# A change to a kernel

A Trainium2 kernel in raw Bass. Each change is traced through the code before it is run; then its result is given, and at the end why.

## The inputs

The reference program's inputs, by name, type and shape:

~~~text
x: float32 [32, 32, 512]
ctx_1024: float32 [32, 257, 512]
mask_1x1xSxS2_bk0: bool [1, 1, 32, 257]
L0_xattn_Wq: float32 [512, 512]
L0_xattn_bq: float32 [512]
L0_xattn_Wk: float32 [512, 512]
L0_xattn_bk: float32 [512]
L0_xattn_Wv: float32 [512, 512]
L0_xattn_bv: float32 [512]
L0_attn_u: float32 [512, 16]
L0_attn_v: float32 [512, 16]
L0_attn_decay_logit: float32 [16]
L0_attn_alpha_logit: float32 [16]
L0_attn_k_base_gate_logit: float32 []
L0_attn_k_base_kernel: float32 [4]
L0_attn_proj_w: float32 [512, 512]
L0_attn_proj_b: float32 [512]
L0_attn_norm1_w: float32 [512]
L0_attn_norm2_w: float32 [512]
L0_attn_mlp_w1: float32 [512, 2048]
L0_attn_mlp_b1: float32 [2048]
L0_attn_mlp_w2: float32 [2048, 512]
L0_attn_mlp_b2: float32 [512]
L0_ffn_Wq: float32 [512, 512]
L0_ffn_Wk: float32 [512, 512]
L0_ffn_Wv: float32 [512, 512]
L0_ffn_Wo: float32 [512, 512]
L0_ffn_g1: float32 [512]
L0_ffn_b1: float32 [512]
L0_ffn_g2: float32 [512]
L0_ffn_b2: float32 [512]
L0_ffn_Wg: float32 [512, 8]
L0_ffn_W1: float32 [8, 512, 256]
L0_ffn_W2: float32 [8, 256, 512]
L1_xattn_wq: float32 [512, 512]
L1_xattn_wk: float32 [512, 512]
L1_xattn_wv: float32 [512, 512]
L1_xattn_wo_w: float32 [512, 512]
L1_xattn_wo_b: float32 [512]
L1_attn_Wq: float32 [512, 512]
L1_attn_bq: float32 [512]
L1_attn_Wk: float32 [512, 512]
L1_attn_bk: float32 [512]
L1_attn_Wv: float32 [512, 512]
L1_attn_bv: float32 [512]
L1_attn_Wo: float32 [512, 512]
L1_attn_bo: float32 [512]
L1_attn_J_attn: float32 [16, 32, 32]
L1_attn_lambda_attn: float32 []
L1_ffn_router_w: float32 [512, 8]
L1_ffn_w1: float32 [8, 512, 512]
L1_ffn_w2: float32 [8, 512, 512]
L1_ffn_shared_gate_up: float32 [512, 1024]
L1_ffn_shared_down: float32 [512, 512]
L1_ffn_shared_gate_w: float32 [512, 1]
~~~

## The kernel

This version passes the check below. Parts that the changes do not touch are left out, as marked.

~~~python
from contextlib import ExitStack
import numpy as np
import concourse.bass as bass
from concourse import mybir
ALU = mybir.AluOpType
ACT = mybir.ActivationFunctionType
AX_X = mybir.AxisListType.X
F32 = mybir.dt.float32
F32R = mybir.dt.float32r
U8 = mybir.dt.uint8
U32 = mybir.dt.uint32
I32 = mybir.dt.int32
P = 128
D = 512
C = D // P
BATCH, SEQ = 32, 32
TOK = BATCH * SEQ
T = TOK // P
PB = P // SEQ
G = TOK // 512
TG = T // G
KEYS = 257
KT = 2
HEADS, DK = 16, 32
HG = 4
R = 16
E = 8
NW = 2
NCT, NCK = 7, 5
NC4 = 2
NVR = 2
NR = 2
NCL = (C - 1) * BATCH + P
NTMP = 4
# ... lines 35 to 40 stand in the diff
SCL = {"decay": (0, R), "alpha": (R, R), "gate": (2 * R, 1), "kern": (2 * R + 1, 4), "lam": (2 * R + 5, 1)}
NSCL = 2 * R + 6
SML = {"uv": (0, 2 * R)}
NSML = 2 * R
SPL = {"wg": (0, E), "router": (E, E + 1), "bk0": (2 * E + 1, 1)}
# ... lines 46 to 49 left out
NCON = 7 * P + E * E + PB + 1
def constants():
    con = np.zeros((P, NCON), np.float32)
# ... lines 53 to 59 left out
    con[:, 6 * P:7 * P] = np.where(k > q, -1e30, 0.0)
    e, f = np.meshgrid(np.arange(E), np.arange(E), indexing="ij")
    con[:, 7 * P:7 * P + E * E] = (f < e).astype(np.float32).reshape(1, -1)
    con[:, -1 - PB:-1] = (np.arange(P)[:, None] // SEQ) == np.arange(PB)
    con[:, -1] = np.arange(P) % SEQ
# ... lines 65 to 70 stand in the diff
    con[:, 0:P] = k < m
    con[:, P:2 * P] = 1.0
    con[:, 2 * P:2 * P + T] = P * np.arange(T)
    con[:, 2 * P + T:] = np.arange(NT)
    return con
# ... lines 76 to 91 stand in the diff
class Jobs:
    def __init__(self):
        self.ready, self.bank, self.drain, self.frees, self.last, self.hi = {}, {}, {}, {}, {}, {}
        self.at, self.count, self.owner = 0, {"act": 0, "dve": 0}, [None] * 8
    def add(self, key, drain, banks=1, unit=None, split=False, at=None):
        self.at = self.at + -self.at % banks if at is None else at
        b = self.at % 8
        before = [self.owner[x] for x in range(b, b + banks) if self.owner[x] is not None]
        need = {}
        for k in before:
            eng, n = self.drain[k]
            need[eng] = max(need.get(eng, 0), n)
        self.frees[key] = need
        for x in range(b, b + banks):
            self.owner[x] = key
        self.at = (b + banks) % 8
        self.bank[key] = b
        self.ready[key] = len(self.ready) + 1
        self.count[drain] += 1
        self.drain[key] = (drain, self.count[drain])
        if split:
            assert drain == "dve"
            self.hi[key] = len(self.hi) + 1
        if unit is not None:
            self.last[unit] = self.ready[key]
def plan():
    J = Jobs()
# ... lines 119 to 127 left out
    def features(name, eng, unit, g, split=False):
# ... lines 129 to 135 left out
    def rows(name):
# ... lines 137 to 230 left out
        if t >= 1:
            J.add(("o5", t - 1), "dve", banks=4, split=True)
    turn(lambda t: J.add(("x5", t), "dve", unit="4.o"), "t8", lambda g: features(("sg",), "act", "5.gate", g))
    rows("rrow")
    for m in range(C):
# ... lines 236 to 244 stand in the diff
            J.add(("m1", i), "act", unit=f"6.w1.{i}")
        if i + 1 < NT:
            J.add(("xt", i + 1), "dve", split=True)
        if i >= 1:
# ... lines 249 to 258 stand in the diff
            return stack.enter_context(nc.sbuf_tensor(name, shape, dt))
        def sem(name):
            return stack.enter_context(nc.semaphore(name))
        X = sb("X", [P, T, D])
        H = sb("H", [P, T, D])
        h_at = nc.sbuf_base - 4 * T * D
        pool_area = sb("pool_area", [P, 4 * 4096])
# ... lines 266 to 283 left out
        T1, B1 = (T1h, T1l), (B1h, B1l)
        W = sb("W", [P, NW, C, D])
        SCP = sb("SCP", [P, NTMP, D])
        clh = nc.alloc_sbuf_tensor_at("clh", [P, NCL], F32R, offset=nc.sbuf_base - 4 * 2 * D)
        cll = nc.alloc_sbuf_tensor_at("cll", [P, NCL], F32R, offset=nc.sbuf_base - 4 * D)
        XN = sb("XN", [P, 2, D])
        vec = sb("vec", [P, len(VEC), C])
        row = sb("row", [P, NR, D])
        scl = sb("scl", [P, NSCL])
# ... lines 293 to 298 stand in the diff
        half = sb("half", [P, R])
        bns = sb("bns", [P, 6])
        mv = sb("mv", [P, T, 2])
        ve = sb("ve", [P, T, 3])
        rs = sb("rs", [P, T, 2])
        tiny = sb("tiny", [P, 16, 64])
# ... lines 305 to 309 left out
        idx = sb("idx", [P, TOP, T], U32)
        eid = sb("eid", [1, NT], I32)
        PS = stack.enter_context(nc.psum_tensor("PS", [P, 8, 512], F32))
        def area(first, *shape):
            n = int(np.prod(shape))
            v = pool_area[:, first:first + n]
            names = " ".join("abcd"[:len(shape)])
            return v if len(shape) == 1 else v.rearrange(f"p ({names}) -> p {names}", **{k: s for k, s in zip("abcd", shape)})
        A0, A1, A2, A3 = (area(4096 * i, C, TOK) for i in range(4))
        A2t, A3t = (area(4096 * i, T, D) for i in (2, 3))
        XNf = XN[:, :, :].rearrange("p a b -> p (a b)")
# ... lines 321 to 327 stand in the diff
        dis_ = jb[:, :, :].rearrange("p a b -> p (a b)")[:, 0:NDIS]
        ident = cst[:, 0:P]
        convm = cst[:, CON["shift"][0]:CON["shift"][0] + P]
        def con_(name):
            a, n = CON[name]
            return cst[:, a:a + n]
        def d_(name):
            a, n = DIS[name]
            return dis_[:, a:a + n]
# ... lines 337 to 342 left out
            return scl[:, a:a + n]
        def bc(ap, *shape):
            return ap.to_broadcast(shape)
        ready = sem("ready")
# ... lines 347 to 353 stand in the diff
        sel_ready = sem("sel_ready")
        idx_ready = sem("idx_ready")
        eid_ready = sem("eid_ready")
# ... lines 357 to 364 stand in the diff
        w_split = sem("w_split")
        tmp_ready = sem("tmp_ready")
        high = sem("high")
        row_in = [sem(f"row_in{i}") for i in range(NR)]
# ... lines 369 to 419 left out
        tmps = {}
# ... lines 421 to 425 left out
        y_copied = lambda i: J.drain["m2", i][1]
        def banks(key, n=1):
            b = J.bank[key]
            return PS[:, b, :] if n == 1 else PS[:, b:b + n, :]
# ... lines 430 to 452 left out
        for shape in ([(C, KEYS)] * 2 + [(KT, D)] * 2 + [(C, KT * P)] * NC4 + [(C, KEYS)] * 2 + [(KT, D)] * 2):
# ... lines 454 to 469 left out
        AT = area(2 * 4096, T, P)
        HH = A3t
        def tok(t):
            return slice(t * P, (t + 1) * P)
# ... lines 474 to 492 stand in the diff
        def low_w(u):
            s = slot(u)
            return Wl[:, s, :, :] if s < NW else W6l[:, s - NW, :, :]
        block = stack.enter_context(nc.Block())
        @block.sync
# ... lines 498 to 511 stand in the diff
                    src = experts[bass.ds(e, 1), int(w[1]) - 1].rearrange("e p c d -> (e p) c d")
                sp.dma_start(raw(u), src).then_inc(w_full[slot(u)], 16)
            def load_row(i, before=None):
                if before is not None:
                    sp.wait_ge(bias_added, added[before, T - 1])
                sp.dma_start(row[:, i % NR, :], rows[i:i + 1, :].to_broadcast([P, D])).then_inc(row_in[i % NR], 16)
            sp.dma_start(cst[:, :], con).then_inc(cst_in, 16)
            for t in range(T):
                sp.dma_start(X[:, t, :], x[t]).then_inc(x_in[t], 16)
            sp.dma_start(vec[:, :, :], vecs).then_inc(const_in, 16)
# ... lines 522 to 524 left out
            sp.dma_start(sml[:, :, :], small).then_inc(const_in, 16)
            sp.dma_start(sc[:, 0:NSPLW], small2).then_inc(const_in, 16)
            sp.dma_start(jb[:, :, :], jbd).then_inc(const_in, 16)
            for j in range(PB):
                sp.dma_start(mk8[j * SEQ:(j + 1) * SEQ, :], mask).then_inc(const_in, 16)
            load_row(0)
            load_row(1)
            def load_ct(i):
                if i == CT_EARLY:
                    sp.wait_ge(ready, J.ready["q", G - 1, C - 1])
# ... lines 535 to 540 left out
                sp.dma_start(CT[i % NCT], ctx_t[i]).then_inc(ctx_t_in[i % NCT], 16)
            def load_ck(i):
# ... lines 543 to 548 left out
                sp.dma_start(CK[i % NCK][:, 0:KT, :], ctx[i, 0:KT * P, :].rearrange("(k p) d -> p k d", p=P)).then_inc(ctx_in[i % NCK], 16)
            def load_cl(t):
                if t >= 2:
                    sp.wait_ge(ready, J.ready["u", t - 2])
                sp.dma_start(CL[t % 2], ctx[t * PB:(t + 1) * PB, KT * P, :]).then_inc(cl_in[t % 2], 16)
# ... lines 554 to 574 left out
            sp.wait_ge(dve_drained, J.drain["t6", T - 1][1])
            sp.wait_ge(ready, J.ready["h2", 3, G - 1, C - 1])
            sp.dma_start(ctxl, ctx_last).then_inc(last_in, 16)
            sp.wait_ge(ready, J.ready["o2", 3, T - 1, 1])
            for b in range(BATCH):
                if b >= NC4:
                    sp.wait_ge(ct_split, b - NC4 + 2)
                sp.dma_start(CT4[b % NC4], ctx_t[b, :, :, 0:KT * P]).then_inc(ctx4_in[b % NC4], 16)
                if b == 1:
                    sp.wait_ge(act_drained, J.drain["vl",][1])
# ... lines 585 to 592 left out
                if NC4 <= b < NC4 + NT:
                    sp.dma_start(xs_dram[b - NC4], Z).then_inc(zeroed, 16)
            v = BATCH - 1
            sp.wait_ge(ready, J.ready["o4", v - NVR])
            sp.dma_start(vrow[0:1, v % NVR, :], VL[v:v + 1, :]).then_inc(vrow_in[v % NVR], 16)
            for u in range(28, TILE0):
# ... lines 599 to 632 stand in the diff
        def _(pe):
            def wait_banks(key):
                for eng, n in J.frees[key].items():
                    pe.wait_ge(drained[eng], n)
            def wait_unit(name):
                u = UNIT[name]
                pe.wait_ge(w_split, u + 1)
                return high_w(u), low_w(u)
# ... lines 641 to 654 left out
            def feature_major(name, w, src, g, ms=range(C)):
                for m in ms:
                    wait_banks(name + (g, m))
                    for c in range(C):
                        mm = split_product(banks(name + (g, m)), cut(w, slice(None), c, slice(m * P, (m + 1) * P)),
                                           cut(src, slice(None), c, grp(g)), c == 0, c == C - 1)
                    mm.then_inc(ready, 1)
            def token_major(key, w, src, t, chunks=range(C)):
                wait_banks(key)
                for c in chunks:
                    mm = split_product(banks(key), cut(src, slice(None), c, tok(t)), cut(w, slice(None), c, slice(None)),
                                       c == chunks[0], c == chunks[-1])
                mm.then_inc(ready, 1)
            def turn(product, name, first=None, xn=xn):
# ... lines 669 to 672 left out
                for t in range(T - LAG, T):
                    if t == T - TAIL and first is not None:
                        wait((name, TG - 1))
                        first()
                    transpose_tile(name, t, xn, XNB[name])
                wait((name, T - 1))
# ... lines 679 to 695 left out
            def wait(key):
                pe.wait_ge(*after(key))
# ... lines 698 to 903 left out
            for b in range(BATCH + 1):
# ... lines 905 to 940 left out
                if b >= 1:
                    wait(("l4", v))
                    wait(("v4", v, 1))
# ... lines 944 to 958 left out
            wait(("o4", BATCH - 1))
            turn(lambda t: token_major(("x4", t), wo4, T1, t), "t7", lambda: feature_major(("q5",), wait_unit("4.q"), T1, 0))
            feature_major(("q5",), wait_unit("4.q"), T1, 1)
# ... lines 962 to 964 left out
            wait(("k5", G - 1, C - 1))
            for g in range(G):
                for m in range(C):
                    wait_banks(("qj", g, m))
                    nc.tensor.matmul(banks(("qj", g, m)), jb[:, m, :], A2[:, m, grp(g)], start=True, stop=True).then_inc(ready, 1)
# ... lines 970 to 972 left out
            wait(("v5", T - 1))
            wait(("qj", G - 1, C - 1))
# ... lines 975 to 981 left out
            def out5(t):
                wait(("o5", t))
                token_major(("x5", t), wo5, T1, t)
            turn(out5, "t8", lambda: feature_major(("sg",), wait_unit("5.gate"), T1, 0), lambda t: H[:, t, :])
            per_token_rows("rrow", T1, "router")
# ... lines 987 to 993 stand in the diff
            at = banks(("pos",))[:, 0:T * E]
            n_of = banks(("pos",))[:, T * E:T * E + E]
            sel = tiny[:, 5, :]
            nc.tensor.matmul(at, d_("earlier"), sel, start=True, stop=False)
            for t in range(T - 1):
                nc.tensor.matmul(at[:, (t + 1) * E:].rearrange("p (t e) -> p t e", e=E), d_("ones"),
                                 bc(sel[:, t * E:(t + 1) * E].unsqueeze(1), P, T - 1 - t, E), start=False, stop=t == T - 2)
# ... lines 1001 to 1009 stand in the diff
                    mm = nc.tensor.transpose(banks(key)[:, c * P:(c + 1) * P], src[:, c * P:(c + 1) * P], ident)
                mm.then_inc(ready, 1)
            def tile_product(key, unit, pair, i):
                w = wait_unit(unit)
# ... lines 1014 to 1018 left out
            def transpose_in(i):
                pe.wait_ge(xs_in[i % NXS], 16 * (i // NXS + 1))
                transpose_rows(("xt", i), XS[:, i % NXS, :])
            transpose_in(0)
            for i in range(NT + 1):
                if i < NT:
                    wait(("xt", i))
                    tile_product(("m1", i), f"6.w1.{i}", (XTh, XTl), i)
                if i + 1 < NT:
                    transpose_in(i + 1)
                if i >= 1:
                    wait(("mt", i - 1))
                    tile_product(("m2", i - 1), f"6.w2.{i - 1}", (HTh, HTl), i - 1)
# ... lines 1032 to 1041 stand in the diff
            def step(ins):
                own[0] += 1
                ins.then_inc(act_step, 1)
# ... lines 1045 to 1051 stand in the diff
                    act.wait_ge(ready, J.last["5.up"])
                nc.scalar.copy(high_w(u), raw(u)).then_inc(w_high, 1)
            def next_after(name):
                split_high(UNIT[name] + NW)
            def drain_features(name, dst, scale=1.0, groups=range(G)):
                for g in groups:
                    for m in range(C):
                        act.wait_ge(ready, J.ready[name + (g, m)])
                        nc.scalar.activation(dst[:, m, grp(g)], banks(name + (g, m)), ACT.Copy, scale=scale).then_inc(act_drained, 1)
            def drain_rows(name, n):
                for g in range(G):
                    act.wait_ge(ready, J.ready[name, g])
                    nc.scalar.copy(XNf[0:n, grp(g)], banks((name, g))[0:n, :]).then_inc(act_drained, 1)
            def high_transposes(name, t, high_part=T1h):
                act.wait_ge(ready, J.ready[name, t])
                nc.scalar.copy(high_part[:, :, tok(t)], banks((name, t)).rearrange("p (c n) -> p c n", c=C)).then_inc(high, 1)
            def high_scaled(name, t, dst, w, b, before):
                act.wait_ge(ready, J.ready[name, t])
                free = before if t < NTMP else (name, t - NTMP)
                if free is not None:
                    act.wait_ge(dve_drained, J.drain[free][1])
                for c in range(C):
                    step(nc.scalar.activation(SCP[:, t % NTMP, c * P:(c + 1) * P], banks((name, t))[:, c * P:(c + 1) * P], ACT.Identity,
                                              scale=w[:, c:c + 1], bias=0.0 if b is None else b[:, c:c + 1]))
                act.wait_ge(act_step, own[0])
                nc.scalar.copy(dst[:, :, tok(t)], SCP[:, t % NTMP, :].rearrange("p (c n) -> p c n", c=C)).then_inc(high, 1)
            def high_of_tmp(key, i, dst):
                act.wait_ge(tmp_ready, tmps[key])
                nc.scalar.copy(dst, SCP[:, i % NTMP, :].rearrange("p (c n) -> p c n", c=C) if len(dst.shape) == 3 else SCP[:, i % NTMP, :]).then_inc(high, 1)
            def high_after_func(name, func, bias, groups=range(G)):
                keys = [name + (g, m) for g in groups for m in range(C)]
                for i in range(len(keys) + 1):
                    if i < len(keys):
# ... lines 1085 to 1087 left out
                        if n >= NTMP:
                            act.wait_ge(dve_drained, J.drain[ring[n - NTMP]][1])
# ... lines 1090 to 1092 left out
                    if i >= 1:
# ... lines 1094 to 1096 left out
                        nc.scalar.copy(B1h[:, key[-1], grp(key[-2])], SCP[:, n % NTMP, :]).then_inc(high, 1)
                    before = mine
            def high_values(name, v):
                act.wait_ge(ready, J.ready[name, v])
                src = banks((name, v), 4)[:, :, 0:P].rearrange("p j (h q) -> p j h q", h=C)
# ... lines 1102 to 1120 left out
            for t in range(T + 1):
                if t < T:
                    act.wait_ge(bias_ready, soft["s", t])
                    nc.scalar.activation(P1[:, t % 2, :], banks(("s", t))[:, 0:KEYS], ACT.Exp, bias=tiny[:, 2 + t % 2, 0:1],
                                         scale=float(D) ** -0.5, accum_out=tiny[:, 4 + t % 2, 0:1]).then_inc(act_drained, 1)
# ... lines 1126 to 1166 left out
            for t in range(T + 1):
                if t < T:
# ... lines 1169 to 1172 left out
                    nc.scalar.activation(SCP[:, t % 2, :].rearrange("p (l n) -> p l n", l=HG), bk[:, :, 0:P], ACT.Copy,
                                         scale=float(DK) ** -0.5).then_inc(act_drained, 1)
# ... lines 1175 to 1249 left out
            def drain_tanh(n, b, dst, th, g):
                for m in range(C):
                    act.wait_ge(ready, J.ready[n, g, m])
                    step(nc.scalar.activation(dst[:, m, grp(g)], banks((n, g, m)), ACT.Identity, bias=v_(b)[:, m:m + 1]))
                    nc.scalar.activation(th[:, m, grp(g)], banks((n, g, m)), ACT.Tanh, bias=v_(b)[:, m:m + 1]).then_inc(act_drained, 1)
# ... lines 1255 to 1262 left out
            act.wait_ge(zeroed, 16 * NT)
# ... lines 1264 to 1267 left out
            for g in range(G):
                for m in range(C):
                    act.wait_ge(ready, J.ready["qj", g, m])
                    nc.scalar.activation(QJ[:, m, grp(g)], banks(("qj", g, m)), ACT.Copy, scale=tiny[:, 11, 0:1]).then_inc(act_drained, 1)
            next_after("4.v")
            for t in range(T + 1):
                if t < T:
                    act.wait_ge(bias_ready, soft["s5", t])
                    nc.scalar.activation(SCP[:, t % 2, :], SCP[:, t % 2, :], ACT.Exp).then_inc(exp_ready, 1)
# ... lines 1277 to 1280 left out
            def gate_silu(g, ms=range(C)):
                for m in ms:
                    act.wait_ge(ready, J.ready["sg", g, m])
                    nc.scalar.activation(A2[:, m, grp(g)], banks(("sg", g, m)), ACT.Silu).then_inc(act_drained, 1)
            gate_silu(0)
            for t in range(T - TAIL, T):
# ... lines 1287 to 1317 stand in the diff
        @block.gpsimd
        def _(pool):
            def power(name, n=1):
                for t in range(T):
                    pool.wait_ge(base_ready, powers[name, t])
                    nc.gpsimd.tensor_tensor(rs[:, t, 0:n], ve[:, t, 0:n], half[:, 0:n], ALU.pow).then_inc(power_ready, 1)
            def add_row(name, dst, reader, first):
                i = ROW.index(name)
                pool.wait_ge(row_in[i % NR], 16 * (i // NR + 1))
                for t in range(T):
                    pool.wait_ge(reader, first + t + 1)
                    nc.gpsimd.tensor_tensor(dst[:, t, :], dst[:, t, :], r_(name), ALU.add).then_inc(bias_added, 1)
# ... lines 1330 to 1348 left out
            pool.wait_ge(zeroed, 16 * NT)
            pool.wait_ge(idx_ready, 1)
            rows_in = xs_dram.rearrange("i p d -> (i p) d")
            for t in range(T):
# ... lines 1353 to 1366 stand in the diff
            def link(ins):
                steps[0] += 1
                ins.then_inc(dve_step, 1)
                dve.wait_ge(dve_step, steps[0])
# ... lines 1371 to 1387 left out
            def norm(name, job, src, t):
# ... lines 1389 to 1391 left out
                xt = XN[:, t % 2, :]
                if name == "n8":
                    nc.vector.tensor_scalar(H[:, t, :], X[:, t, :], mv[:, t, 0:1], rs[:, t, 0:1],
                                            ALU.subtract, ALU.mult).then_inc(xn_ready, 1)
                elif name == "n3":
                    nc.vector.tensor_scalar(xt, H[:, t, :], rs[:, t, 0:1], None, ALU.mult).then_inc(xn_ready, 1)
                elif name == "n2":
                    link(nc.vector.tensor_scalar(H[:, t, :], X[:, t, :], mv[:, t, 0:1], rs[:, t, 0:1], ALU.subtract, ALU.mult))
                    nc.vector.tensor_scalar(HH[:, t, :], H[:, t, :], rs[:, t, 1:2], None, ALU.mult).then_inc(qk_scaled, 1)
                elif name == "n4":
                    link(nc.vector.tensor_scalar(H[:, t, :], X[:, t, :], mv[:, t, 0:1], rs[:, t, 0:1], ALU.subtract, ALU.mult))
                    nc.vector.tensor_scalar(xt, H[:, t, :], rs[:, t, 1:2], None, ALU.mult).then_inc(xn_ready, 1)
                else:
                    nc.vector.tensor_scalar(xt, src[:, t, :], mv[:, t, 0:1], rs[:, t, 0:1],
                                            ALU.subtract, ALU.mult).then_inc(xn_ready, 1)
            def turn(drain_product, name, job, src, drain_tile, first=None):
# ... lines 1408 to 1423 left out
            def split_low(u):
                if u >= len(UNITS):
                    return
                dve.wait_ge(w_high, u + 1)
                nc.vector.tensor_tensor(low_w(u), raw(u), high_w(u).bitcast(F32), ALU.subtract).then_inc(w_split, 1)
            def next_after(name):
                split_low(UNIT[name] + NW)
            def low(key, pair, at, src=None, bias=None):
                dve.wait_ge(high, J.hi[key])
                hi, lo = pair[0][at], pair[1][at]
                src = banks(key) if src is None else src
                if len(hi.shape) == 3:
                    src = src.rearrange("p (c n) -> p c n", c=C)
# ... lines 1437 to 1448 left out
            def low_values(name, v):
                dve.wait_ge(high, J.hi[name, v])
                src = banks((name, v), 4)[:, :, 0:P].rearrange("p j (h q) -> p j h q", h=C)
# ... lines 1452 to 1499 left out
            link(nc.vector.tensor_scalar(dec[:, 2, :], dec[:, 1, :], con_("pos"), None, ALU.mult))
# ... lines 1501 to 1627 left out
            def route(name, cols, renorm):
# ... lines 1629 to 1632 left out
                src = banks((name,))[:, 0:T * cols].rearrange("p (t e) -> p t e", e=cols)
# ... lines 1634 to 1646 left out
                link(nc.vector.tensor_tensor(rank_in[:, 1, :, :], rank_in[:, 1, :, :], bc(con_("before").unsqueeze(1), P, T, E * E), ALU.mult))
# ... lines 1648 to 1662 left out
            def weighted(key, t, e):
                dve.wait_ge(ready, J.ready[key])
                nc.vector.scalar_tensor_tensor(X[:, t, :], banks(key), cw[:, t, e:e + 1], X[:, t, :],
                                               ALU.mult, ALU.add).then_inc(dve_drained, 1)
# ... lines 1667 to 1702 left out
            for b in range(BATCH):
# ... lines 1704 to 1712 left out
                nc.vector.tensor_tensor(S, banks(("s4", b), 4)[:, :, 0:KEYS], bc(mk[:, :].unsqueeze(1), P, C, KEYS), ALU.mult).then_inc(dve_drained, 1)
                dve.wait_ge(dve_drained, J.drain["s4", b][1])
# ... lines 1715 to 1721 left out
                nc.vector.tensor_tensor(S, S, bc(tiny[:, 1, 8:8 + C].unsqueeze(2), P, C, KEYS), ALU.mult).then_inc(prob_ready, 1)
# ... lines 1723 to 1727 left out
            turn(out4_drain, "n7", "t7", X, lambda t: low_transposes("t7", t))
# ... lines 1729 to 1732 left out
            for t in range(T):
                dve.wait_ge(ready, J.ready["v5", t])
                nc.vector.tensor_tensor(A2t[:, t, :], banks(("v5", t)), bias, ALU.add).then_inc(dve_drained, 1)
            next_after("4.v")
            for t in range(T):
                dve.wait_ge(ready, J.ready["s5", t])
                bk = banks(("s5", t), 4)
                nc.vector.scalar_tensor_tensor(SCP[:, t % 2, :].rearrange("p (l n) -> p l n", l=HG), bk[:, :, 0:P], float(DK) ** -0.5,
                                               bc(con_("causal").unsqueeze(1), P, HG, P), ALU.mult, ALU.add).then_inc(dve_drained, 1)
                dve.wait_ge(dve_drained, J.drain["s5", t][1])
# ... lines 1743 to 1750 left out
            turn(out5_drain, "n8", "t8", X, lambda t: low_transposes("t8", t))
            next_after("4.o")
            route("r6", E + 1, False)
            te = lambda row: tiny[:, row, :].rearrange("p (t e) -> p t e", e=E)
# ... lines 1755 to 1761 stand in the diff
            n_of = banks(("pos",))[:, T * E:T * E + E]
            link(nc.vector.tensor_tensor(over, bc(n_of.unsqueeze(2), P, E, T), bc(d_("full").unsqueeze(1), P, E, T), ALU.is_gt))
            link(nc.vector.reduce_sum(tiles, over, AX_X))
            link(nc.vector.tensor_tensor(over, bc(tiles.unsqueeze(1), P, E, E),
                                         con_("before").rearrange("p (e f) -> p e f", f=E), ALU.mult))
            link(nc.vector.reduce_sum(first_tile, over, AX_X))
            nc.vector.scalar_tensor_tensor(place, bc(first_tile.unsqueeze(1), P, T, E), float(P), at,
                                           ALU.mult, ALU.add).then_inc(dve_drained, 1)
            dve.wait_ge(dve_drained, J.drain["pos",][1])
            link(nc.vector.scalar_tensor_tensor(place, place, 1.0, sel, ALU.add, ALU.mult))
            step(nc.vector.reduce_max(last_slot, place, AX_X))
            link(nc.vector.reduce_sum(both, place, AX_X))
            step(nc.vector.tensor_tensor(first_slot, both, last_slot, ALU.subtract))
# ... lines 1775 to 1790 stand in the diff
            for g in range(G):
                for m in range(C):
                    i = g * C + m
                    dve.wait_ge(act_drained, J.drain["sg", g, m][1])
                    dve.wait_ge(ready, J.ready["su", g, m])
                    nc.vector.tensor_tensor(SCP[:, i % NTMP, :], banks(("su", g, m)), A2[:, m, grp(g)], ALU.mult).then_inc(tmp_ready, 1)
                    if i:
# ... lines 1798 to 1808 stand in the diff
                if i >= 1:
                    split_low(TILE0 + 2 * i + 3)
# ... lines 1811 to 1824 stand in the diff
    A = {k: np.asarray(v) for k, v in inp.items()}
    def unit(w):
        return w.reshape(C, P, D).transpose(1, 0, 2)
    mats = [A["L0_xattn_Wq"].T, A["L0_xattn_Wk"], A["L0_xattn_Wv"].T, A["L0_attn_proj_w"].T]
# ... lines 1829 to 1839 left out
    units = np.ascontiguousarray(np.stack([unit(m) for m in mats]))
# ... lines 1841 to 1843 left out
    vecs = np.ascontiguousarray(np.stack(vs).reshape(len(VEC), C, P).transpose(2, 0, 1))
    rows = np.stack([A["L0_xattn_bv"], A["L0_attn_proj_b"], A["L0_attn_mlp_b2"], A["L1_xattn_wo_b"], A["L1_attn_bv"], A["L1_attn_bo"]])
# ... lines 1846 to 1850 left out
    small = np.ascontiguousarray(sm.reshape(C, P, NSML).transpose(1, 0, 2))
    jbd = np.zeros((P, C, P), np.float32)
# ... lines 1853 to 1855 left out
    ctx = A["ctx_1024"]
    arrays = {
        "x_dram": np.ascontiguousarray(A["x"].reshape(T, P, D)),
        "ctx_dram": np.ascontiguousarray(ctx),
        "ctx_t_dram": np.pad(ctx.transpose(0, 2, 1).reshape(BATCH, C, P, KEYS).transpose(0, 2, 1, 3), ((0, 0), (0, 0), (0, 0), (0, 1))),
        "ctx_last_dram": np.ascontiguousarray(ctx[:, KEYS - 1, :].reshape(BATCH, C, P).transpose(2, 1, 0)),
        "mask_dram": np.ascontiguousarray(A["mask_1x1xSxS2_bk0"].reshape(SEQ, KEYS)),
# ... lines 1863 to 1873 stand in the diff
    return r.results[0]["out_dram"].reshape(BATCH, SEQ, D)
~~~

## The check

Each version is built for the chip and then run in the instruction-level simulator with its race detector on. The run must end, and the outputs must be finite and agree with the reference within bounds. A version can fail by a data race, a semaphore race, a deadlock, NaN or inf, wrong values, a read of memory that it has not written, or a refusal by the build. The simulator fills memory that was never written with NaN and refuses most reads of bytes that still belong to an earlier tile. The race detector takes semaphore waits and drains, with what follows from them, as order. Queue order serves between TensorE's matmuls and transposes, except in the row-tile case below; on another engine it does not order a compute instruction's write after an earlier compute instruction's read, whatever the distance. It also counts as data races, when nothing orders them, two engines on one PSUM bank and 32-partition quadrant, reads included; two matmuls from different row tiles of one tiling mode into one bank and quadrant; and two Pool instructions in which different Q7 cores both read or both write the same 16 partitions, the cores being counted from each operand's start partition. A wait on an engine's compute instruction covers its earlier compute instructions. Most reads of SBUF or PSUM bytes last written under another tensor's name are refused, padding included.

## Change 1, to the kernel above

~~~diff
--- before.py
+++ after.py
@@ -35,6 +35,7 @@
 TOP = 2
 NT = (TOK * TOP + E * (P - 1)) // P
 NW6 = 4
+NRAW = 5
 NXS, NHS, NYS = 3, 2, 3
 VEC = ["bq0", "norm1", "norm2", "mb10", "mb11", "mb12", "mb13", "g1", "b1", "g2", "b2", "bq5", "bk5"]
 ROW = ["bv0", "proj_b", "mb2", "wo_b", "bv5", "bo5"]
@@ -65,6 +66,13 @@
     return con
 DIS = {"earlier": (0, P), "ones": (P, P), "full": (2 * P, T), "tile": (2 * P + T, NT)}
 NDIS = 2 * P + T + NT
+def dispatch_rows():
+    con = np.zeros((P, TOP * T + NT, 2), np.uint32)
+    for k in range(TOP):
+        for t in range(T):
+            con[:, k * T + t, 0] = k * TOK + t * P + np.arange(P)
+    con[:, TOP * T:, 0] = (TOP * TOK + np.arange(P))[:, None]
+    return con.reshape(P, -1)
 def dispatch_constants():
     con = np.zeros((P, NDIS), np.float32)
     k, m = np.meshgrid(np.arange(P), np.arange(P), indexing="ij")
@@ -76,16 +84,15 @@
 UNITS = (["0.wq", "0.wk", "0.wv", "1.proj"] + [f"1.w{i}.{b}" for b in range(4) for i in (1, 2)]
          + ["2.q", "2.k", "2.v", "2.o"] + [f"2.w{i}.{b}" for b in range(4) for i in (1, 2)]
          + ["3.q", "3.k", "3.v", "3.o", "4.q", "4.k", "4.v", "4.o"]
-         + ["5.gate", "5.up"])
+         + ["5.gate", "5.up", "5.down"])
 TILE0 = len(UNITS)
 def tile_order():
     order = [("w1", 0)]
     for i in range(1, NT):
         order += [("w1", i), ("w2", i - 1)]
     return order + [("w2", NT - 1)]
-UNITS += [f"6.{w}.{i}" for w, i in tile_order()] + ["5.down"]
-DOWN_ROW = TILE0
-EXPERT_ROW = TILE0 + 1
+UNITS += [f"6.{w}.{i}" for w, i in tile_order()] + ["5.down.again"]
+EXPERT_ROW = TILE0
 UNIT = {name: i for i, name in enumerate(UNITS)}
 LAG = 3
 TAIL = 2
@@ -236,9 +243,12 @@
         J.add(("sg", 1, m), "act", unit="5.gate")
         if m == 0:
             J.add(("r6",), "dve")
-    J.add(("pos",), "dve")
+        if m == 2:
+            J.add(("pos",), "dve")
     for g in range(G):
         features(("su",), "dve", "5.up", g, True)
+    for t in range(TG):
+        J.add(("os", t), "dve", unit="5.down")
     J.add(("xt", 0), "dve", split=True)
     for i in range(NT + 1):
         if i < NT:
@@ -249,10 +259,10 @@
             J.add(("m2", i - 1), "act", unit=f"6.w2.{i - 1}")
         if i < NT:
             J.add(("mt", i), "dve", split=True)
-    for t in range(T):
-        J.add(("os", t), "dve", unit="5.down")
+    for t in range(TG, T):
+        J.add(("os", t), "dve", unit="5.down.again")
     return J
-def build(nc, x, ctx, ctx_t, ctx_last, mask, units, vecs, rows, scalars, small, small2, jbd, con, dis, xs_dram, ys_dram, out):
+def build(nc, x, ctx, ctx_t, ctx_last, mask, units, vecs, rows, scalars, small, small2, jbd, con, dis, meta, xs_dram, yt_dram, meta_dram, out):
     J = plan()
     with ExitStack() as stack:
         def sb(name, shape, dt=F32):
@@ -293,6 +303,11 @@
         sml = sb("sml", [P, C, NSML])
         cst = sb("cst", [P, NCON])
         jb = sb("jb", [P, C, P])
+        rest_at = nc.sbuf_base - 4 * C * P + 4 * (NDIS + -NDIS % 8)
+        idx2 = nc.alloc_sbuf_tensor_at("idx2", [P, TOP, T], U32, offset=rest_at)
+        whose = nc.alloc_sbuf_tensor_at("whose", [P, TOP, T, 2], U32, offset=rest_at + 4 * TOP * T)
+        of_slot = nc.alloc_sbuf_tensor_at("of_slot", [P, NT, 2], U32, offset=rest_at + 4 * 3 * TOP * T)
+        assert NDIS + 8 + 3 * TOP * T + 2 * NT <= C * P
         mk8 = sb("mk8", [P, KEYS], U8)
         mk = sb("mk", [P, KEYS])
         nm = sb("nm", [P, KEYS])
@@ -321,7 +336,8 @@
         Hf = H[:, :, :].rearrange("p a b -> p (a b)")
         QJ = Hf.rearrange("p (c t) -> p c t", c=C)
         rank_in = area(3 * 4096, 2, T, E * E)
-        W6 = area(2 * 4096, NW6 - NW, C, D)
+        W6 = area(2 * 4096, 2, C, D)
+        W6s = SCP[:, :, :]
         XS = A3t[:, 0:NXS, :]
         HS = A3t[:, NXS:NXS + NHS, :]
         YS = A3t[:, NXS + NHS:NXS + NHS + NYS, :]
@@ -347,7 +363,15 @@
         act_drained = sem("act_drained")
         dve_drained = sem("dve_drained")
         drained = {"act": act_drained, "dve": dve_drained}
-        w_full = [sem(f"w_full{i}") for i in range(NW6)]
+        w_full = [sem(f"w_full{i}") for i in range(NRAW)]
+        whose_in = sem("whose_in")
+        whose_ready = sem("whose_ready")
+        meta_in = sem("meta_in")
+        meta_zeroed = sem("meta_zeroed")
+        meta_scattered = sem("meta_scattered")
+        of_slot_in = sem("of_slot_in")
+        y_in = [sem(f"y_in{i}") for i in range(T // 2)]
+        x_done = sem("x_done")
         zero_made = sem("zero_made")
         zeroed = sem("zeroed")
         dis_in = sem("dis_in")
@@ -357,8 +381,6 @@
         scattered = sem("scattered")
         xs_in = [sem(f"xs_in{i}") for i in range(NXS)]
         ys_out = [sem(f"ys_out{i}") for i in range(NYS)]
-        gathered = [sem(f"gathered{i}") for i in range(T)]
-        gather_used = sem("gather_used")
         small_high = sem("small_high")
         small_split = sem("small_split")
         w_high = sem("w_high")
@@ -474,19 +496,18 @@
         def grp(g):
             return slice(g * 512, (g + 1) * 512)
         def slot(u):
-            return u % NW if u < TILE0 else (u - TILE0) % NW6
+            return u % NW if u < TILE0 else (u - TILE0 + 1) % NW6
+        def raw_slot(u):
+            return u % NW if u < TILE0 else (u - TILE0 + 1) % NRAW
+        def earlier(u, place):
+            return max((v for v in range(u) if place(v) == place(u)), default=None)
         def fills(u):
-            if u < TILE0:
-                return u // NW + 1
-            k = u - TILE0
-            return k // NW6 + 1 + (TILE0 // NW if k % NW6 < NW else 0)
+            return sum(raw_slot(v) == raw_slot(u) for v in range(u + 1))
         def before_in_slot(u):
-            if u < TILE0 + NW:
-                return u - NW if u >= NW else None
-            return u - NW6 if u >= TILE0 + NW6 else None
+            return earlier(u, slot)
         def raw(u):
-            s = slot(u)
-            return W[:, s, :, :] if s < NW else W6[:, s - NW, :, :]
+            s = raw_slot(u)
+            return W[:, s, :, :] if s < NW else W6[:, s - NW, :, :] if s < NRAW - 1 else W6s
         def high_w(u):
             s = slot(u)
             return Wh[:, s, :, :] if s < NW else W6h[:, s - NW, :, :]
@@ -498,14 +519,14 @@
         def _(sp):
             experts = units[EXPERT_ROW:EXPERT_ROW + 2 * E].rearrange("(e w) p c d -> e w p c d", w=2)
             def load_unit(u):
-                if before_in_slot(u) is not None:
-                    sp.wait_ge(w_split, before_in_slot(u) + 1)
+                if earlier(u, raw_slot) is not None:
+                    sp.wait_ge(w_split, earlier(u, raw_slot) + 1)
                 elif u >= TILE0:
-                    sp.wait_ge(tmp_ready, tmps["su", G - 1, C - 1])
+                    sp.wait_ge(dve_drained, J.drain["su", G - 1, C - 1][1])
                 if u < TILE0:
                     src = units[u]
-                elif UNITS[u] == "5.down":
-                    src = units[DOWN_ROW]
+                elif UNITS[u] == "5.down.again":
+                    src = units[UNIT["5.down"]]
                 else:
                     _, w, i = UNITS[u].split(".")
                     e = sp.value_load(eid[0:1, int(i):int(i) + 1], min_val=0, max_val=E - 1)
@@ -599,34 +620,25 @@
                 load_unit(u)
                 if u == 29:
                     load_row(5, "wo_b")
-            sp.wait_ge(ready, J.ready["qj", G - 1, C - 1])
-            sp.dma_start(dis_, dis).then_inc(dis_in, 16)
-            def load_tile(i):
-                if i < NT:
-                    if i >= NXS:
-                        sp.wait_ge(ready, J.ready["xt", i - NXS])
-                    sp.dma_start(XS[:, i % NXS, :], xs_dram[i]).then_inc(xs_in[i % NXS], 16)
-            def store_tile(i):
-                sp.wait_ge(act_drained, y_copied(i))
-                sp.dma_start(ys_dram[i], YS[:, i % NYS, :]).then_inc(ys_out[i % NYS], 16)
+                if u == TILE0 - 2:
+                    sp.wait_ge(ready, J.ready["qj", G - 1, C - 1])
+                    sp.dma_start(dis_, dis).then_inc(dis_in, 16)
+                    sp.dma_start(whose[:, :, :, :], meta[:, 0:TOP * T * 2].rearrange("p (k t n) -> p k t n", k=TOP, n=2)).then_inc(whose_in, 16)
+                    sp.dma_start(of_slot[:, :, :], meta[:, TOP * T * 2:].rearrange("p (i n) -> p i n", n=2)).then_inc(meta_in, 16)
+                    sp.wait_ge(meta_in, 16)
+                    sp.dma_start(meta_dram.rearrange("p (i n) -> p i n", n=2), of_slot[:, :, :]).then_inc(meta_zeroed, 16)
             sp.wait_ge(eid_ready, 1)
-            for k in range(NW6):
-                load_unit(TILE0 + k)
-            sp.wait_ge(scattered, 16 * TOP * T)
-            for i in range(NXS):
-                load_tile(i)
-            for k in range(NW6, 2 * NW6):
-                load_unit(TILE0 + k)
-            for i in range(NT + 1):
-                if i >= 1:
-                    load_tile(i + NXS - 1)
-                    if TILE0 + 2 * i + 7 < len(UNITS):
-                        load_unit(TILE0 + 2 * i + 7)
-                    store_tile(i - 1)
-                if TILE0 + 2 * i + 8 < len(UNITS):
-                    load_unit(TILE0 + 2 * i + 8)
-            for t in range(T):
-                sp.wait_ge(dve_drained, J.drain["os", t][1])
+            for u in range(TILE0, len(UNITS)):
+                load_unit(u)
+            for n in range(NYS):
+                sp.wait_ge(ys_out[n], 16 * len(range(n, NT, NYS)))
+            sp.wait_ge(w_split, len(UNITS))
+            for t in range(0, T, 2):
+                for k, dst in enumerate((H, A2t)):
+                    src = yt_dram[k * TOK + t * P:k * TOK + (t + 2) * P, :].rearrange("(t p) d -> p t d", p=P)
+                    sp.dma_start(dst[:, t:t + 2, :], src).then_inc(y_in[t // 2], 16)
+            for t in range(T):
+                sp.wait_ge(x_done, TOP * (t + 1))
                 sp.dma_start(out[t], X[:, t, :]).then_inc(stored, 16)
             sp.wait_ge(stored, 16 * T)
         @block.tensor
@@ -987,7 +999,7 @@
             w = wait_unit("5.gate")
             feature_major(("sg",), w, T1, 1, [0])
             per_token("r6", "rrow", E + 1)
-            feature_major(("sg",), w, T1, 1, range(1, C))
+            feature_major(("sg",), w, T1, 1, [1, 2])
             pe.wait_ge(sel_ready, 1)
             pe.wait_ge(dis_in, 16)
             wait_banks(("pos",))
@@ -1001,9 +1013,16 @@
             for t in range(T):
                 mm = nc.tensor.matmul(n_of, d_("ones"), sel[:, t * E:(t + 1) * E], start=t == 0, stop=t == T - 1)
             mm.then_inc(ready, 1)
+            feature_major(("sg",), w, T1, 1, [3])
             w = wait_unit("5.up")
             for g in range(G):
                 feature_major(("su",), w, T1, g)
+            def shared_out(unit, tokens):
+                w = wait_unit(unit)
+                for t in tokens:
+                    wait(("su", t // TG, C - 1))
+                    token_major(("os", t), w, B1, t)
+            shared_out("5.down", range(TG))
             def transpose_rows(key, src):
                 wait_banks(key)
                 for c in range(C):
@@ -1032,10 +1051,7 @@
                 if i < NT:
                     wait(("m1", i))
                     transpose_rows(("mt", i), HS[:, i % NHS, :])
-            w = wait_unit("5.down")
-            for t in range(T):
-                wait(("su", t // TG, C - 1))
-                token_major(("os", t), w, B1, t)
+            shared_out("5.down.again", range(TG, T))
         @block.scalar
         def _(act):
             own = [0]
@@ -1045,7 +1061,7 @@
             def split_high(u):
                 if u >= len(UNITS):
                     return
-                act.wait_ge(w_full[slot(u)], 16 * fills(u))
+                act.wait_ge(w_full[raw_slot(u)], 16 * fills(u))
                 if before_in_slot(u) is not None:
                     act.wait_ge(ready, J.last[UNITS[before_in_slot(u)]])
                 elif u >= TILE0:
@@ -1287,31 +1303,46 @@
                 high_transposes("t8", t)
             next_after("4.o")
             drain_rows("rrow", E + 1)
-            gate_silu(1)
+            gate_silu(1, [0])
             act.wait_ge(bias_ready, soft["r6"])
             nc.scalar.activation(tiny[:, 6, :], tiny[:, 6, :], ACT.Exp).then_inc(exp_ready, 1)
             nc.scalar.activation(tiny[:, 12, 0:T], tiny[:, 12, 0:T], ACT.Exp, scale=-1.0).then_inc(exp_ready, 1)
+            gate_silu(1, range(1, C))
+            next_after("5.gate")
             for g in range(G):
                 for m in range(C):
                     high_of_tmp(("su", g, m), g * C + m, B1h[:, m, grp(g)])
-            for k in range(NW6):
+            def load_tile(i):
+                if i < NT:
+                    nc.scalar.dma_start(XS[:, i % NXS, :], xs_dram[i]).then_inc(xs_in[i % NXS], 16)
+            act.wait_ge(scattered, 16 * TOP * T)
+            for i in range(NXS):
+                load_tile(i)
+            for k in range(2):
                 split_high(TILE0 + k)
             def high_tile(key, dst, i):
                 act.wait_ge(ready, J.ready[key])
                 nc.scalar.copy(dst[:, i % 2, :], banks(key)).then_inc(high, 1)
             high_tile(("xt", 0), XTh, 0)
+            load_tile(NXS)
+            for k in range(2, NW6):
+                split_high(TILE0 + k)
             for i in range(NT + 1):
                 if i < NT:
                     act.wait_ge(ready, J.ready["m1", i])
                     nc.scalar.activation(HS[:, i % NHS, :], banks(("m1", i)), ACT.Silu).then_inc(act_drained, 1)
                 if i + 1 < NT:
                     high_tile(("xt", i + 1), XTh, i + 1)
+                    load_tile(i + 1 + NXS)
                 if i >= 1:
                     split_high(TILE0 + 2 * i + 3)
                     act.wait_ge(ready, J.ready["m2", i - 1])
                     if i - 1 >= NYS:
                         act.wait_ge(ys_out[(i - 1) % NYS], 16 * ((i - 1) // NYS))
-                    nc.scalar.copy(YS[:, (i - 1) % NYS, :], banks(("m2", i - 1))).then_inc(act_drained, 1)
+                    elif i == 1:
+                        act.wait_ge(of_slot_in, 16)
+                    nc.scalar.activation(YS[:, (i - 1) % NYS, :], banks(("m2", i - 1)), ACT.Copy,
+                                         scale=of_slot[:, i - 1, 1:2].bitcast(F32)).then_inc(act_drained, 1)
                 if i < NT:
                     high_tile(("mt", i), HTh, i)
                     split_high(TILE0 + 2 * i + 4)
@@ -1353,14 +1384,20 @@
                 for k in range(TOP):
                     nc.gpsimd.indirect_dma_start(rows_in, bass.IndirectOffsetOnAxis(idx[:, k, t:t + 1], 0),
                                                  H[:, t, :], None).then_inc(scattered, 16)
-            rows_out = ys_dram.rearrange("i p d -> (i p) d")
-            for n in range(NYS):
-                pool.wait_ge(ys_out[n], 16 * len(range(n, NT, NYS)))
-            for n in range(TOP * T):
-                if n >= T:
-                    pool.wait_ge(gather_used, n - T + 1)
-                nc.gpsimd.indirect_dma_start(H[:, n % T, :], None, rows_out,
-                                             bass.IndirectOffsetOnAxis(idx[:, n % TOP, n // TOP:n // TOP + 1], 0)).then_inc(gathered[n % T], 16)
+            slots = meta_dram.rearrange("p (i n) -> (p i) n", n=2)
+            pool.wait_ge(meta_zeroed, 16)
+            pool.wait_ge(whose_ready, 1)
+            for t in range(T):
+                for k in range(TOP):
+                    nc.gpsimd.indirect_dma_start(slots, bass.IndirectOffsetOnAxis(idx2[:, k, t:t + 1], 0),
+                                                 whose[:, k, t, :], None).then_inc(meta_scattered, 16)
+            pool.wait_ge(meta_scattered, 16 * TOP * T)
+            nc.gpsimd.dma_start(of_slot[:, :, :], meta_dram.rearrange("p (i n) -> p i n", n=2)).then_inc(of_slot_in, 16)
+            pool.wait_ge(of_slot_in, 16)
+            for i in range(NT):
+                pool.wait_ge(act_drained, y_copied(i))
+                nc.gpsimd.indirect_dma_start(yt_dram, bass.IndirectOffsetOnAxis(of_slot[:, i, 0:1], 0),
+                                             YS[:, i % NYS, :], None).then_inc(ys_out[i % NYS], 16)
         @block.vector
         def _(dve):
             steps = [0]
@@ -1755,7 +1792,7 @@
             sel, place, over, one = te(5), te(2), te(3), te(7)
             tiles, first_tile, end_tile = (tiny[:, 4, i * E:(i + 1) * E] for i in range(3))
             last_slot, both, first_slot = (tiny[:, 8, i * T:(i + 1) * T] for i in range(3))
-            slot_w = [tiny[:, 9, k * T:(k + 1) * T] for k in range(TOP)]
+            part_of, cell = tiny[:, 9, 0:TOP * T], tiny[:, 10, 0:TOP * T]
             dve.wait_ge(dis_in, 16)
             dve.wait_ge(ready, J.ready["pos",])
             at = banks(("pos",))[:, 0:T * E].rearrange("p (t e) -> p t e", e=E)
@@ -1775,16 +1812,27 @@
             step(nc.vector.tensor_scalar(idx[:, 1, :], last_slot, 1.0, None, ALU.subtract))
             fence()
             nc.vector.tensor_scalar(idx[:, 0, :], first_slot, 1.0, None, ALU.subtract).then_inc(idx_ready, 1)
+            dve.wait_ge(idx_ready, 1)
             link(nc.vector.tensor_tensor(end_tile, tiles, first_tile, ALU.add))
             past = rank_in[0:1, 1, :, :].rearrange("p t n -> p (t n)")[:, 0:NT * E].rearrange("p (i e) -> p i e", e=E)
             link(nc.vector.tensor_tensor(past, bc(d_("tile")[0:1].unsqueeze(2), 1, NT, E), bc(end_tile[0:1].unsqueeze(1), 1, NT, E), ALU.is_ge))
             e_of = rank_in[0:1, 0, 0, 0:NT]
             link(nc.vector.reduce_sum(e_of, past, AX_X))
             nc.vector.tensor_scalar(eid[:, :], e_of, float(E - 1), None, ALU.min).then_inc(eid_ready, 1)
+            dve.wait_ge(whose_in, 16)
             for k, at_ in enumerate((first_slot, last_slot)):
                 link(nc.vector.tensor_tensor(one, place, bc(at_.unsqueeze(2), P, T, E), ALU.is_equal))
                 link(nc.vector.tensor_tensor(one, one, cw[:, :, 0:E], ALU.mult))
-                link(nc.vector.reduce_sum(slot_w[k], one, AX_X))
+                link(nc.vector.reduce_sum(whose[:, k, :, 1].bitcast(F32), one, AX_X))
+            ix = idx[:, :, :].rearrange("p k t -> p (k t)")
+            link(nc.vector.tensor_scalar(part_of, ix, 1.0 / P, None, ALU.mult))
+            reached = pool_area[:, 3 * 4096:3 * 4096 + TOP * T * NT].rearrange("p (s i) -> p s i", i=NT)
+            link(nc.vector.tensor_tensor(reached, bc(part_of.unsqueeze(2), P, TOP * T, NT),
+                                         bc(d_("tile").unsqueeze(1), P, TOP * T, NT), ALU.is_ge))
+            link(nc.vector.reduce_sum(cell, reached, AX_X))
+            link(nc.vector.tensor_scalar(cell, cell, 1.0, float(1 - NT * P), ALU.subtract, ALU.mult))
+            nc.vector.scalar_tensor_tensor(idx2[:, :, :].rearrange("p k t -> p (k t)"), ix, float(NT), cell,
+                                           ALU.mult, ALU.add).then_inc(whose_ready, 1)
             dve.wait_ge(exp_ready, exps["sig"])
             link(nc.vector.tensor_scalar(tiny[:, 12, 0:T], tiny[:, 12, 0:T], 1.0, None, ALU.add))
             link(nc.vector.reciprocal(cw[:, :, E], tiny[:, 12, 0:T]))
@@ -1798,11 +1846,17 @@
                         gp, mp = divmod(i - 1, C)
                         low_tmp(("su", gp, mp), B1, (A_, mp, grp(gp)), i - 1)
             low_tmp(("su", G - 1, C - 1), B1, (A_, C - 1, grp(G - 1)), G * C - 1)
-            for k in range(NW6):
-                split_low(TILE0 + k)
             def low_tile(key, pair, i):
                 low(key, pair, (A_, i % 2, A_))
+            split_low(TILE0)
+            for t in range(2):
+                weighted(("os", t), t, E)
+            split_low(TILE0 + 1)
+            for t in range(2, TG):
+                weighted(("os", t), t, E)
             low_tile(("xt", 0), (XTh, XTl), 0)
+            for k in range(2, NW6):
+                split_low(TILE0 + k)
             for i in range(NT + 1):
                 if i + 1 < NT:
                     low_tile(("xt", i + 1), (XTh, XTl), i + 1)
@@ -1811,14 +1865,16 @@
                 if i < NT:
                     low_tile(("mt", i), (HTh, HTl), i)
                     split_low(TILE0 + 2 * i + 4)
-            for t in range(T):
-                for k in range(TOP):
-                    n = TOP * t + k
-                    dve.wait_ge(gathered[n % T], 16 * (n // T + 1))
-                    nc.vector.scalar_tensor_tensor(X[:, t, :], H[:, n % T, :], slot_w[k][:, t:t + 1], X[:, t, :],
-                                                   ALU.mult, ALU.add).then_inc(gather_used, 1)
-                    dve.wait_ge(gather_used, n + 1)
+            for t in range(TG, T):
                 weighted(("os", t), t, E)
+            for t in range(T):
+                dve.wait_ge(y_in[t // 2], 16 * TOP)
+                for k, src in enumerate((H, A2t)):
+                    if k:
+                        dve.wait_ge(x_done, TOP * t + k)
+                    elif t == 0:
+                        dve.wait_ge(dve_drained, J.drain["os", T - 1][1])
+                    nc.vector.tensor_tensor(X[:, t, :], X[:, t, :], src[:, t, :], ALU.add).then_inc(x_done, 1)
 def kernel(**inp):
     import concourse.bacc as _bacc
     from concourse.bass_utils import run_bass_kernel_spmd as _run
@@ -1863,11 +1919,12 @@
         "units_dram": units, "vecs_dram": vecs, "rows_dram": rows, "scalars_dram": scalars, "small_dram": small,
         "small_split_dram": np.pad(spl, ((0, 0), (0, NSPLW - C * NSPL))),
         "jbd_dram": jbd, "con_dram": constants(),
-        "dis_dram": dispatch_constants(),
+        "dis_dram": dispatch_constants(), "meta_in_dram": dispatch_rows(),
     }
     nc = _bacc.Bacc("TRN2", target_bir_lowering=False, num_devices=1)
     args = [nc.dram_tensor(k, v.shape, mybir.dt.from_np(v.dtype), kind="ExternalInput").ap() for k, v in arrays.items()]
-    args += [nc.dram_tensor(k, (NT, P, D), F32, kind="Internal").ap() for k in ("xs_dram", "ys_dram")]
+    for name, shape, dt in (("xs_dram", (NT, P, D), F32), ("yt_dram", (TOP * TOK + P, D), F32), ("meta_dram", (P, NT * 2), U32)):
+        args.append(nc.dram_tensor(name, shape, dt, kind="Internal").ap())
     args.append(nc.dram_tensor("out_dram", (T, P, D), F32, kind="ExternalOutput").ap())
     build(nc, *args)
     r = _run(nc, [arrays], core_ids=[0])
~~~

### Trace

1. Hunks in diff order.
   - Constants: `NRAW = 5`; `dispatch_rows` makes uint32 slot metadata.
   - Units: "5.down" moves to index 34, so `TILE0` goes from 34 to 35, and "5.down.again" is appended.
   - Plan: `pos` moves after `sg` m=2; `os` 0..3 moves before `xt` 0; `os` 4..7 stays last.
   - Build: `idx2`, `whose` and `of_slot` alias the tail of `jb`; `W6s` aliases `SCP`.
   - Semaphores: several added; `gathered` and `gather_used` go.
   - Slots: `slot` is mod 4 and `raw_slot` mod 5, both offset by one.
   - SP: `load_unit` waits, metadata DMAs, a flat unit loop, and y loads into `H` and `A2t`.
   - PE: `shared_out` runs twice.
   - Act: `next_after("5.gate")` added, tile loads moved here, `YS` scaled.
   - Pool: metadata scatter, and a y scatter in place of the gather.
   - DVE: metadata arithmetic, early `os`, reordered `split_low` calls, a new tail of adds.

2. Counts. `NT` = (2048 + 1016)//128 = 23. Units up to `TILE0`: 4+8+4+8+8+3 = 35, with 5.gate = 32, 5.up = 33, 5.down = 34. Then 46 tile units take 35..80, and "5.down.again" is 81. `len(UNITS)` = 82. DRAM row 34 was `DOWN_ROW` and is now `UNIT["5.down"]`; `EXPERT_ROW` is 35 as before. The weight rows still match.

3. Space in `jb`: `NDIS` = 256+8+23 = 287, rounded up to 288. Then 16 words of `idx2`, 32 of `whose`, and `of_slot` at +48 for 46 words: 288+48+46 = 382 ≤ 512. Who writes them first? `whose` and `of_slot` come from `meta` DMAs after `wait_ge(ready, J.ready["qj", G - 1, C - 1])`, the last `jb` matmul. `idx2` is written whole by DVE before `whose_ready`. No stale-name read.

4. Raw slots. Unit 35 → 1, 36 → 2, 37 → 3, 38 → 4 (`SCP`), 39 → 0. Can the load of 38 overwrite a live temporary? It has no earlier owner and waits for `dve_drained` of the last `su`. `low` waits on `high` before it subtracts, so the Act read is covered too. `low_tmp`'s body is left out; its use as the `su` drain is what the plan names. Load 39 waits `w_split` ≥ 35. Slots 2 and 3 lie in `A2`, whose last reader is the `su` multiply, covered by the same wait.

5. `w_split` by producer. Every unit needs one `split_high(u)` on Act and one `split_low(u)` on DVE; PE's `wait_unit` waits for `w_split` ≥ u+1.
   - Act: `next_after("4.v")` does 32, `next_after("4.o")` does 33, the new `next_after("5.gate")` does 34. Then come 35, 36, then 37, 38, then the loop with `TILE0 + 2 * i + 4` and `+ 3`: 39, 40, 41 and so on to 81.
   - DVE: `next_after("4.v")` does 32 and `next_after("4.o")` does 33. Where is 34?

6. Following DVE from `next_after("4.o")`: `route("r6", ...)`, the `pos` arithmetic, the metadata arithmetic, the sigmoid lines, the `su` loop with `low_tmp`, then `split_low(TILE0)`, which is 35. The hunks at old lines 1755–1761, 1775–1790 and 1798–1808 join the printed lines 1762–1774 and 1791–1797 with no gap, so nothing stands between except `route`'s body. Could an unseen unchanged line split 34? The old `TILE0` was 34, and the old code already did that index in `for k in range(NW6): split_low(TILE0 + k)`. An unchanged call with the same index would have split tile unit 0 twice. The printed lines therefore give no `split_low` for unit 34.

7. Consequence at the front. DVE reaches `split_low(35)` with `w_split` = 34. It waits `w_high` ≥ 36, which Act reaches after its high copies of 34 and 35; SP can load 35 since that waits `w_split` ≥ 34. The split raises `w_split` to 35. PE's `wait_unit("5.down")` wants 35 and passes, though low slot 0 still holds 5.gate's low part. So `os` 0..3 use a wrong low half: a small finite error, and no unordered access, because PE's wait on `w_split` covers the old writer too.

8. Middle of the loop. After `split_low(u)` the count is u, one short. Unit 35 wants 36, met by `split_low(36)`. Unit 38 (w1.2) wants 39, met at DVE trip 0 by `split_low(39)`, before PE trip 2 needs it. Unit 39 (w2.1) wants 40, met at DVE trip 1. Loads want u−4 and are looser. The splits run one unit ahead, so the loop proceeds on the shifted count.

9. Last trip. DVE trip 23: `TILE0 + 2*23 + 3` = 84 returns at once. Trip 22: +47 is 82, which returns, and +48 returns. Trip 21: +45 = 80 and +46 = 81 are done. DVE increments end with unit 81, giving 34 + 47 = 81. Unit 80 (w2.22) wants 81, met by `split_low(81)`. `shared_out("5.down.again", ...)` calls `wait_unit`, wanting 82. No later instruction increments `w_split`. PE stops; DVE then waits for ever in `weighted(("os", 4), 4, E)`; SP also stops at `sp.wait_ge(w_split, len(UNITS))`. The Trainium skill lists an unsatisfiable semaphore wait among the usual causes of a kernel-level hang.

10. Other places.
   - `YS`: Act waits `ys_out` from i−1 = 3, and the scatter waits `y_copied(i)`, so buffer reuse is ordered. `of_slot` is reread before Act's first scale through `of_slot_in` 16.
   - Does Pool's reload of `of_slot` race the SP store from it? Pool waits `meta_zeroed` 16 first; that closes.
   - Padding slots of several tiles all name rows 2048+p of `yt_dram`. Neighbouring scatters are not ordered with each other, and two empty neighbouring tiles would write the same dump rows. This depends on routing and on how indirect rows are tracked; no output reads those rows.
   - The tail adds in `X`: k=1 waits `x_done` for k=0, and t=0 waits the last `os`. Ordered.

11. Weighing. The missing low split of unit 34 costs one increment that two waits for 82 need, on every schedule. The stale low half in step 7 comes earlier but raises no stop. The dump-row overlap is only possible. The forecast is that the run hangs with PE at "5.down.again".

Verdict before the run: it deadlocks (chance of passing: 6 in 100).

### Result

The version deadlocked.

~~~text
DeadlockException: Deadlock detected!
simulate(): machine quiescent with 17 timeline(s) still parked — deadlock:
  core 0 I-13768: parked on SemWait { wait: SyncWait { sync_type: semaphore, id: 101, ant_name: Some("act_drained"), wait_mode: sem_ge_imm, wait_value: Some(226), wait_reg: None }, receive_overhead_ns: 12 }
  core 0 I-16376: parked on SemWait { wait: SyncWait { sync_type: semaphore, id: 107, ant_name: Some("w_full4"), wait_mode: sem_ge_imm, wait_value: Some(16), wait_reg: None }, receive_overhead_ns: 4 }
  core 0 I-17055: parked on SemWait { wait: SyncWait { sync_type: semaphore, id: 101, ant_name: Some("act_drained"), wait_mode: sem_ge_imm, wait_value: Some(228), wait_reg: None }, receive_overhead_ns: 8 }
  core 0 I-19851: parked on SemWait { wait: SyncWait { sync_type: semaphore, id: 134, ant_name: Some("w_high"), wait_mode: sem_ge_imm, wait_value: Some(39), wait_reg: None }, receive_overhead_ns: 7 }
[cut]
~~~

## Trying a fix

Act parks on `w_full4` at 16, which is `split_high(38)`: raw slot 4, first fill. DVE waits for `w_high` 39 in `split_low(38)`, PE for `act_drained` 226 (`m1` 0) and Pool for 228 (`y_copied(0)`), all behind Act. The change makes Act wait on `w_full[raw_slot(u)]`, but the unchanged line in `load_unit` increments `w_full[slot(u)]`. For unit 38 `slot` is 4 % 4 = 0 while `raw_slot` is 4 % 5 = 4, so its load raises `w_full0` and nothing ever raises `w_full4`. The load must signal its raw buffer, because `fills` counts by that. Steps 5 and 9 hold as well: DVE has no low split of unit 34, so `w_split` would end at 81. That split must come before `split_low(TILE0)`.

~~~diff
--- before.py
+++ after.py
@@ -532,5 +532,5 @@
                     e = sp.value_load(eid[0:1, int(i):int(i) + 1], min_val=0, max_val=E - 1)
                     src = experts[bass.ds(e, 1), int(w[1]) - 1].rearrange("e p c d -> (e p) c d")
-                sp.dma_start(raw(u), src).then_inc(w_full[slot(u)], 16)
+                sp.dma_start(raw(u), src).then_inc(w_full[raw_slot(u)], 16)
             def load_row(i, before=None):
                 if before is not None:
@@ -1849,4 +1849,5 @@
             def low_tile(key, pair, i):
                 low(key, pair, (A_, i % 2, A_))
+            next_after("5.gate")
             split_low(TILE0)
             for t in range(2):
~~~

Each load now raises the semaphore that `fills` counts, so unit 38 gives `w_full4` its 16. The added split makes DVE match Act unit for unit, and `w_split` reaches 82. Act's high copy of 34 comes before its `su` copies, so the new wait is met. No space is added. The main risk left is the y scatters: neighbouring padded tiles write the same dump rows of `yt_dram` with no wait between them, which the hang may have hidden. Chance of passing: 62 in 100.

The patched version failed with a data race.

~~~text
RaceCondition: Single-core race (core 0)
WRITE(yt_dram) without proper synchronization with prior op WRITE(yt_dram) that updates ys_out1 to 48, but this WRITE only waited on ys_out1 >= 32. Both are SDMA packets (numbered per (queue, engine) ring, over the whole run, in the order their producers registered them): prior is packet #40 on SWDGE queue 0 (qPoolDynamic) engine 12; current is packet #42 on SWDGE queue 0 (qPoolDynamic) engine 12: same ring (engine 12), but no packet from #40 up to (not including) #42 carries DMB or WB, and a bit on the later packet itself orders nothing before it. Remedy: DMB or WB on the earlier packet (or o [cut]
[cut]
~~~

### A second try, on top of the first

The first fault is gone: the run gets past `w_full4`, and the overlap that step 10 called possible now shows. Prior packet #40 raises `ys_out1` to 48, the third count on `ys_out[1]`, so it is the scatter of tile 7. The 16 row scatters, 16 metadata scatters and the reload come first on this queue; at one packet each, current #42 is likely tile 9. It follows `y_copied(9)`, by which Act had waited for `ys_out[1]` only to 32, at tile 7. Unfilled slots keep row `TOP * TOK` + p from `dispatch_rows`, so two part-filled tiles write the same dump rows of `yt_dram`. One ring does not order a write after a write. Each scatter must wait for the one before it, which orders every pair, whatever the routing.

~~~diff
--- before.py
+++ after.py
@@ -1397,4 +1397,6 @@
             for i in range(NT):
                 pool.wait_ge(act_drained, y_copied(i))
+                if i:
+                    pool.wait_ge(ys_out[(i - 1) % NYS], 16 * ((i - 1) // NYS + 1))
                 nc.gpsimd.indirect_dma_start(yt_dram, bass.IndirectOffsetOnAxis(of_slot[:, i, 0:1], 0),
                                              YS[:, i % NYS, :], None).then_inc(ys_out[i % NYS], 16)
~~~

Tile i is scattered only after tile i - 1 has landed, so no two scatters are in flight together, and 7 and 9 are ordered through 8. The awaited count is the full sum on that semaphore, and its next increment comes from a scatter issued after the wait. A scatter needs nothing later to finish, so no deadlock is added. The remaining risk is in the tail: the loads into `H` and `A2t`, and the values. Chance of passing: 80 in 100.

The patched version passed the check.

The run confirms both patches together; the split of unit 34 was not tested alone, and the patched version was not run on a chip. The wait cures the overlap but adds more order than needed: scatters with no row in common now also wait, so their overlap is given up. "Each scatter must wait for the one before it" is false: `dispatch_rows` could give each tile its own dump rows in a larger `yt_dram`.

## Why change 1 failed

The deciding rule comes from the code: a wait needs an increment on the same semaphore. Before the change one `slot` served both signal and wait. A chip would hang too; the Trainium skill's page on debugging hangs lists an unsatisfiable semaphore wait as a cause.

Second fault: within one ring a write after an earlier write is not ordered. Before the change each `ys_dram[i]` was a separate destination.

The trace in hindsight. It reached the outcome by a wrong cause: the missing `split_low` for unit 34, found in steps 5 to 9. That fault is real and the patched version does not have it, but the run stops earlier; a stop there was not run.

Step 4 placed unit 38 in raw slot 4 and never set `w_full[slot(u)]` against Act's `w_full[raw_slot(u)]`.

Step 8, "the loop proceeds on the shifted count", is false: Act and DVE both park before their tile loops, so the splits that it places in DVE trips 0 and 1 are never made either.

The stop of PE at "5.down.again" in steps 9 and 11 is false: PE parks on `act_drained` 226, behind Act, and `w_split` gets only to 37, from units 35, 36 and 37 after 34. Step 9's stops for DVE in `weighted(("os", 4), 4, E)` and for SP at `sp.wait_ge(w_split, len(UNITS))` are false too: DVE parks at `split_low(38)`, and SP gets no further than the load of unit 42, which reuses unit 37's raw slot and wants `w_split` ≥ 38.

Step 6 left `route`'s body unseen. Step 10's doubt about the dump rows was right, and step 11 weighed it too lightly: with this check's routing they race. That no output reads those rows does not excuse the unordered writes in this check, though it means that they cannot change the outputs. The tiles need be neither empty nor neighbours.

To carry over. When a change gives a buffer ring its own index function, check by hand, at the first unit that lands in the new slot, that the load's increment, the consumer's wait and the fill count all come to the same semaphore. When padding is scattered to dump rows, check which scatters share them and what orders those writes.
